# Embedding lookup, feature fusion, attention, FFN and top-weight token routing

A Trainium2 kernel in raw Bass, and a series of changes to it. Each change is traced through the code, then its result is given.

The kernel runs 32 groups of four sequences, 128 tokens each, with tokens on the partitions. Pool gathers table rows into two alternating `G` buffers, PE does the transposes and matmuls into eight PSUM banks, ACT and DVE move results out of PSUM, and SP issues the remaining DMAs. Every engine runs the same software pipeline: step `i` handles groups `i + 3` down to `i - 2` at different stages, with integer steps at both ends and a `Fori` of two steps per turn between them. Counting semaphores order the engines: `wait` asks for `g * per + k`, and `ends` issues a wait only when the group is an integer. Towards the end, the 63 largest routing weights of each sequence scale `Y`, which is added into `R` and stored.

## The inputs

The reference program's inputs, by name, type and shape:

~~~text
x: int32 [128, 128]
L0_tok_emb_table: float32 [25001, 64]
L0_tok_geo_table: float32 [25001, 64]
L0_tok_visit_table: float32 [25001, 24]
L0_tok_w_item: float32 [64, 64]
L0_tok_b_item: float32 [64]
L0_tok_w_geo: float32 [64, 64]
L0_tok_b_geo: float32 [64]
L0_tok_w_visit: float32 [24, 64]
L0_tok_b_visit: float32 [64]
L0_tok_w_fuse: float32 [192, 64]
L0_tok_b_fuse: float32 [64]
L0_tok_ln_gamma: float32 [64]
L0_tok_ln_beta: float32 [64]
L0_attn_Wq: float32 [64, 64]
L0_attn_bq: float32 [64]
L0_attn_Wk: float32 [64, 64]
L0_attn_bk: float32 [64]
L0_attn_Wv: float32 [64, 64]
L0_attn_bv: float32 [64]
L0_attn_Wo: float32 [64, 64]
L0_attn_bo: float32 [64]
L0_ffn_attention_mask: float32 [8, 1, 1, 1024]
L0_ffn_wr: float32 [64, 1]
L0_ffn_br: float32 [1]
L0_ffn_w1: float32 [64, 256]
L0_ffn_b1: float32 [256]
L0_ffn_w2: float32 [256, 64]
L0_ffn_b2: float32 [64]
~~~

## The kernel

This version passes the check below. Parts that the changes do not touch are left out, as marked.

~~~python
from contextlib import ExitStack
import concourse.bass as bass
from concourse import mybir
F32 = mybir.dt.float32
F32R = mybir.dt.float32r
BF16 = mybir.dt.bfloat16
I32 = mybir.dt.int32
ALU = mybir.AluOpType
ACT = mybir.ActivationFunctionType
AX = mybir.AxisListType.X
P = 128
D = 64
VD = 24
FEAT = 2 * D + VD
HEADS = 4
HD = D // HEADS
VC = 32
HID = 4 * D
GB = 4
NG = P // GB
GT = GB * P
ROW = P // HEADS
KEEP = P // 2 - 1
LN_EPS = 1e-5
SCALE = HD ** -0.5
LOWEST = -3.0e38
FIRST = 4
TAIL = P - GB * 4
PARTS = ((0, TAIL), (TAIL, P))
DVE_SUMS = ((0, 16), (16, 8), (24, 8), (32, 8), (40, 8), (48, 8), (TAIL, 8), (P - GB, GB))
POOL_SUMS = ((56, 8), (64, 8), (72, 8), (80, 8), (88, 8), (96, 8), (104, 8), (TAIL + 8, 4))
ACT_SCALES = (1, 2, 3)
STORES = "PPPDDPPPPDDDDPDD"
_COLS = [
# ... lines 35 to 44 left out
PACKED = _at
def build(nc, ids, table, turned, packed, out):
    with ExitStack() as ctx:
        def sb(name, shape, dt=F32):
            return ctx.enter_context(nc.sbuf_tensor(name, shape, dt))
        def sem(name):
            return ctx.enter_context(nc.semaphore(name))
# ... lines 52 to 63 left out
        R = sb("R", [P, P, D])
        Y = sb("Y", [P, P, D])
        W = sb("W", [P, P])
        idx = [sb(f"idx{p}", [P, GB], I32) for p in range(2)]
        G = [sb(f"G{p}", [P, GB + 1, FEAT]) for p in range(2)]
# ... lines 69 to 90 left out
        V = [sb(f"V{p}", [P, GB, HEADS, VC]) for p in range(2)]
# ... lines 92 to 113 left out
        psum = ctx.enter_context(nc.psum_tensor("psum", [P, 8, 512], F32))
# ... lines 115 to 121 left out
        S = {n: sem(n) for n in (
# ... lines 123 to 142 left out
        passed = sem("passed")
        def wait(eng, name, per, g, k=None, alone=False):
            k = per if k is None else k
            if type(g) is int:
                if g < 0:
                    return
                if g >= NG:
                    g, k = NG - 1, per
            eng.wait_ge(S[name], g * per + k)
            if alone and type(g) is not int:
                eng.sem_inc(passed, 1)
        def ends(eng, name, per, g, k=None, alone=False):
            if type(g) is int:
                wait(eng, name, per, g, k, alone)
        def on(g):
            return type(g) is not int or 0 <= g < NG
        def of(tile, g):
            return tile[:, bass.ds(g * GB, GB)]
        def pipeline(eng, step, ahead=2):
            turns = (NG - ahead - FIRST) // 2
            for i in range(-2, FIRST):
                step(i, i % 2, i // 2)
            with eng.Fori(0, turns) as t:
                for odd in range(2):
                    step(t * 2 + (FIRST + odd), odd, t + FIRST // 2)
            for i in range(FIRST + 2 * turns, NG - 2):
                step(i, i % 2, i // 2)
        def late(i):
            return type(i) is int and i >= NG
        def filling(i):
            return type(i) is int and i < 0
        def ffn_bank(d):
            return 1 if late(d + 1) else 6
        Q_BANKS, K_BANKS = (3, 4), (1, 2)
        def two_banks(banks, part=0):
            first, last = banks
            return psum[:, first:last + 1, part * 2 * P:(part + 1) * 2 * P]
        def by_row(tile):
            return tile.rearrange("p (r n) -> p r n", r=2)
        def slot(s):
            at = s % 2 * 2 + s // 2
            return slice(at * P, (at + 1) * P), at
        def wo_bank(e):
            return bank[3] if late(e + 1) else bank[6]
        def items(tile):
            apart = 2 * FEAT + D
            pairs = tile.rearrange("p b f -> p (b f)")[:, 0:2 * apart].rearrange(
                "p (j r) -> p j r", j=2)
            return pairs[:, :, 0:2 * FEAT].rearrange("p j (b f) -> p j b f", b=2)[:, :, :, 0:D]
        def in_pairs(tile):
            return tile[:, :, :].rearrange("p (j b) d -> p j b d", j=2)
        block = ctx.enter_context(nc.Block())
        @block.sync
        def _(sp):
            sp.dma_start(ids_sb[:, :], ids).then_inc(ids_in, 16)
            sp.dma_start(wt[:, :], packed).then_inc(consts_in, 16)
            sp.wait_ge(zeros_ready, 3)
            def step(i, odd, half):
                c = i
                if on(c):
                    wait(sp, "max_t_ready", 1, c)
                    sp.dma_start(q_s[odd][HD:P:ROW, :].rearrange("h (b q) -> h b q", b=GB),
                                 max_t[:, :]).then_inc(S["max_row_in"], 16)
            pipeline(sp, step)
            step(NG - 2, 0, NG // 2 - 1)
            step(NG - 1, 1, NG // 2 - 1)
            def store(first, count):
                sp.dma_start(out[first:first + count, :, :].rearrange("b t d -> t b d"),
                             R[:, first:first + count, :]).then_inc(stored, 16)
            n_dve = n_pool = 0
            for who in STORES:
                if who == "D":
                    sp.wait_ge(summed, n_dve + 1)
                    store(*DVE_SUMS[n_dve])
                    n_dve += 1
                else:
                    sp.wait_ge(pool_summed, n_pool + 1)
                    store(*POOL_SUMS[n_pool])
                    n_pool += 1
            sp.wait_ge(stored, 16 * len(STORES))
        @block.gpsimd
        def _(pool):
            def fetch(g, par):
                wait(pool, "idx_ready", 1, g, alone=True)
                wait(pool, "gt_ready", 1, g - 2, alone=True)
                wait(pool, "gv_ready", 1, g - 2, alone=True)
                wait(pool, "u_ready", 1, g - 2, alone=True)
                for b in range(GB):
                    pool.indirect_dma_start(
                        G[par][:, b, :], None, turned if b >= 2 else table,
                        bass.IndirectOffsetOnAxis(ap=idx[par][:, b:b + 1], axis=0),
                    ).then_inc(gathered[par], 16)
            def rstd(ve, rs, src, dst, g):
                wait(pool, src, 1, g, alone=True)
                pool.tensor_tensor(rs[:, :], ve[:, :], minus_half[:, :], ALU.pow
                                   ).then_inc(S[dst], 1)
            def base(g, par):
                wait(pool, "h1_ready", 1, g - 1, alone=True)
                pool.tensor_tensor(
                    u0[:, :, :], of(valid, g).unsqueeze(2).to_broadcast([P, GB, D]),
                    b_tenth[:, :].unsqueeze(1).to_broadcast([P, GB, D]), ALU.mult
                ).then_inc(S["u0_ready"], 1)
                wait(pool, "u0_ready", 1, g, alone=True)
                pool.tensor_tensor(in_pairs(u), in_pairs(u0), items(G[par][:, :, :]), ALU.add
                                   ).then_inc(S["u_ready"], 1)
            def visit(g, par, g_half):
                pool.wait_ge(gathered[par], g_half * 64 + 64)
                wait(pool, "vt_ready", 1, g - 1, alone=True)
                pool.tensor_copy(gv[:, :, :], G[par][:, 0:GB, 2 * D:FEAT]).then_inc(S["gv_ready"], 1)
            pool.wait_ge(ids_ready, 2)
            fetch(0, 0)
            pool.memset(minus_half[:, :], -0.5)
            pool.memset(neg_max[:, :], 0.0)
            pool.memset(o[:, :, :], 0.0).then_inc(zeros_ready, 1)
            pool.wait_ge(zeros_ready, 1)
            pool.memset(o[:, :, D:D + 1], 1.0).then_inc(zeros_ready, 1)
            for p in range(2):
                pool.memset(V[p][:, :, :, HD + 1:VC], 0.0)
                last = pool.memset(V[p][:, :, :, HD:HD + 1], 1.0)
            last.then_inc(zeros_ready, 1)
            visit(0, 0, 0)
            pool.wait_ge(consts_ready, 1)
            base(0, 0)
            def add_routed(n):
                first, count = POOL_SUMS[n]
                part = slice(first, first + count)
                pool.tensor_tensor(Y[:, part, :], Y[:, part, :],
                                   coef[:, part].unsqueeze(2).to_broadcast([P, count, D]),
                                   ALU.mult).then_inc(pool_scaled, 1)
                pool.wait_ge(pool_scaled, n + 1)
                pool.tensor_tensor(R[:, part, :], R[:, part, :], Y[:, part, :], ALU.add
                                   ).then_inc(pool_summed, 1)
            def weighted(d):
                wait(pool, "x3_ready", 1, d, alone=True)
                wait(pool, "w_ready", 1, d - 1, alone=True)
                pool.tensor_tensor(xw[:, :, :], x3[:, :, :],
                                   w["wr"].unsqueeze(1).to_broadcast([P, GB, D]), ALU.mult
                                   ).then_inc(S["xw_ready"], 1)
            def add_x3(d):
                wait(pool, "x3_ready", 1, d, alone=True)
                pool.tensor_tensor(of(R, d), of(R, d), x3[:, :, :], ALU.add
                                   ).then_inc(S["r_ready"], 1)
            def step(i, odd, half):
                a, d, nxt = i + 2, i - 2, i + 3
                if on(d):
                    rstd(ve3, rs3, "ve3_ready", "rs3_ready", d)
                if on(nxt):
                    fetch(nxt, 1 - odd)
                if on(a):
                    rstd(ve1, rs1, "ve1_ready", "rs1_ready", a)
                if on(nxt):
                    visit(nxt, 1 - odd, half + 1 + odd)
                if on(d):
                    weighted(d)
                if on(d):
                    add_x3(d)
                if on(nxt):
                    base(nxt, 1 - odd)
                if on(a):
                    rstd(ve2, rs2, "ve2_ready", "rs2_ready", a)
            pipeline(pool, step, ahead=3)
            rstd(ve3, rs3, "ve3_ready", "rs3_ready", NG - 4)
            weighted(NG - 4)
            add_x3(NG - 4)
            rstd(ve3, rs3, "ve3_ready", "rs3_ready", NG - 3)
            weighted(NG - 3)
            add_x3(NG - 3)
# ... lines 310 to 328 left out
        def _(act):
            def scale_routed(n):
                act.wait_ge(coef_ready, 1)
                wait(act, "y_ready", 1, TAIL // GB - 1)
                first, count = DVE_SUMS[n]
                for q in range(first, first + count):
                    last = act.activation(Y[:, q, :], Y[:, q, :], ACT.Copy, scale=coef[:, q:q + 1])
                last.then_inc(act_scaled, 1)
            act.wait_ge(consts_ready, 1)
            act.wait_ge(zeros_ready, 3)
            act.activation(table_for[0:1, 2:3], ident[0:1, 0:1], ACT.Gelu)
            def exponentials(c, h):
                ends(act, "pv_ready", 1, c - 1)
                wait(act, "st_ready", HEADS, c, h + 1)
                act.activation(prob[:, :, h, :], bank[h].rearrange("p (b q) -> p b q", b=GB),
                               ACT.Exp, scale=SCALE).then_inc(S["prob_ready"], 1)
            def hidden(d, m):
                ends(act, "f2_ready", 1, d - 1)
                wait(act, "f1_ready", 4, d)
                act.activation(by_row(hid[:, m, :]), two_banks((ffn_bank(d), ffn_bank(d) + 1), m),
                               ACT.Gelu_apprx_tanh, bias=w["b_1"][:, m:m + 1]
                               ).then_inc(S["hid_ready"], 1)
            def gathered_out(a):
                wait(act, "gt_ready", 1, a)
                act.activation(ig_in[:, :], bank[4][:, :], ACT.Copy).then_inc(S["gt_out"], 1)
            def visits_out(a):
                wait(act, "vt_ready", 1, a)
                act.activation(vi_in[0:GB * VD, :], bank[5][0:GB * VD, 0:P], ACT.Copy
                               ).then_inc(S["vt_out"], 1)
            def item_geo(a):
                wait(act, "ig_ready", 1, a)
                act.activation(by_row(cat[:, :]), two_banks((6, 7)), ACT.Gelu, bias=w["b_ig"]
                               ).then_inc(S["cat_ready"], 1)
            def visit(a):
                wait(act, "vi_ready", 1, a)
                act.activation(catv[:, :], bank[4][:, 0:2 * P], ACT.Gelu, bias=w["b_vi"]
                               ).then_inc(S["catv_ready"], 1)
            def values_out(e):
                wait(act, "pv_ready", 1, e)
                act.activation(pv_t[:, :], bank[5][:, :], ACT.Copy
                               ).then_inc(S["pvt_out"], 1)
            def x2_out(b):
                wait(act, "xt_ready", 1, b)
                ends(act, "v_ready", 1, b - 1)
                act.activation(x2t[:, :], bank[4][:, 0:2 * P], ACT.Copy).then_inc(S["x2t_ready"], 1)
            def fuse(a):
                wait(act, "fu_ready", 1, a)
                ends(act, "ft_ready", 1, a - 1)
                act.activation(fused[:, :], bank[6][:, 0:2 * P], ACT.Gelu, bias=w["b_fu"]
                               ).then_inc(S["fused_ready"], 1)
            def maxima_out(c):
                wait(act, "mt_ready", 1, c)
                ends(act, "max_row_in", 16, c - 1)
                act.activation(max_t[:, :], bank[0][0:GB * HEADS, 0:P], ACT.Copy
                               ).then_inc(S["max_t_ready"], 1)
            def x3_out(d):
                wait(act, "x3t_ready", 1, d)
                act.activation(x3t[:, :], bank[ffn_bank(d) + 1][:, 0:2 * P], ACT.Copy
                               ).then_inc(S["x3t_out"], 1)
            def load_for_ffn():
                act.activation(table_for[0:1, 0:1], ident[0:1, 0:1], ACT.Gelu_apprx_tanh)
            def queries_out(b, odd):
                wait(act, "q_ready", 2, b)
                ends(act, "st_ready", HEADS, b - 2)
                act.activation(by_row(q_s[1 - odd][:, :]), two_banks(Q_BANKS),
                               ACT.Identity, bias=w["b_q"]).then_inc(S["qs_ready"], 1)
            def load_for_exp():
                act.activation(table_for[0:1, 1:2], ident[0:1, 0:1], ACT.Exp)
            def step(i, odd, half):
                a, b, c, e, d = i + 2, i + 1, i, i - 1, i - 2
                if on(e):
                    exponentials(e, 2)
                if on(e):
                    exponentials(e, 3)
                if on(e):
                    exponentials(e, 0)
                if on(e):
                    exponentials(e, 1)
                if on(a):
                    gathered_out(a)
                if on(a):
                    visits_out(a)
                if on(a):
                    item_geo(a)
                if on(a):
                    visit(a)
                if on(e):
                    values_out(e)
                if on(b):
                    x2_out(b)
                if on(a):
                    fuse(a)
                if on(c):
                    maxima_out(c)
                if on(d):
                    x3_out(d)
                if on(d):
                    load_for_ffn()
                if on(b):
                    queries_out(b, odd)
                if on(d):
                    hidden(d, 0)
                if on(d):
                    hidden(d, 1)
            pipeline(act, step)
            exponentials(NG - 3, 2)
            exponentials(NG - 3, 3)
            exponentials(NG - 3, 0)
            exponentials(NG - 3, 1)
# ... lines 438 to 441 left out
            load_for_ffn()
            queries_out(NG - 1, 0)
            hidden(NG - 4, 0)
            hidden(NG - 4, 1)
# ... lines 446 to 469 left out
            hidden(NG - 1, 1)
            scale_routed(3)
        @block.vector
        def _(dve):
            dve.wait_ge(ids_in, 16)
            dve.tensor_scalar(idx_all[:, :], ids_sb[:, :], 0, 25000, ALU.max, ALU.min
                              ).then_inc(ids_ready, 1)
            dve.tensor_scalar(valid[:, :], ids_sb[:, :], 0, None, ALU.not_equal
                              ).then_inc(ids_ready, 1)
            dve.wait_ge(ids_ready, 2)
            dve.tensor_copy(idx[0][:, :], of(idx_all, 0)).then_inc(S["idx_ready"], 1)
            dve.memset(ones[:, :], 1.0)
            dve.wait_ge(consts_in, 16)
            dve.tensor_copy(wo_part[:, 0, :], w["w_o"])
            dve.tensor_copy(ident_bf[:, :], ident)
            dve.tensor_scalar(g_tenth[:, :], w["gamma"], 0.1, None, ALU.mult)
            dve.tensor_scalar(b_tenth[:, :], w["beta"], 0.1, None, ALU.mult
                              ).then_inc(vector_step, 1)
            dve.wait_ge(vector_step, 1)
            dve.tensor_tensor(wo_rest[:, 0, :], w["w_o"], wo_part[:, 0, :], ALU.subtract
                              ).then_inc(vector_step, 1)
            dve.wait_ge(vector_step, 2)
            dve.tensor_copy(wo_part[:, 1, :], wo_rest[:, 0, :]).then_inc(vector_step, 1)
            dve.wait_ge(vector_step, 3)
            dve.tensor_tensor(wo_rest[:, 1, :], wo_rest[:, 0, :], wo_part[:, 1, :], ALU.subtract
                              ).then_inc(vector_step, 1)
            dve.wait_ge(vector_step, 4)
            dve.tensor_copy(wo_part[:, 2, :], wo_rest[:, 1, :]).then_inc(consts_ready, 1)
            setup_steps = 4
            dve.wait_ge(consts_ready, 1)
            dve.wait_ge(zeros_ready, 3)
            def stats(src, st, done, g):
                for b in range(GB):
                    last = dve.bn_stats(st[:, b, :], src(b))
                last.then_inc(S[done], 1)
            def means(st, mv, st_done, mv_done, g):
                wait(dve, st_done, 1, g, alone=True)
                for b in range(GB):
                    last = dve.bn_aggr(mv[:, b, :], st[:, b, :])
                last.then_inc(S[mv_done], 1)
            def variances(mv, ve, mv_done, ve_done, g):
                wait(dve, mv_done, 1, g)
                dve.tensor_scalar(ve[:, :], mv[:, :, 1], LN_EPS, None, ALU.add
                                  ).then_inc(S[ve_done], 1)
            def over_features(column):
                return column.unsqueeze(2).to_broadcast([P, GB, D])
            def center(dst, src, mv, done, g):
                wait(dve, "mv" + done[1:], 1, g)
                dve.tensor_tensor(dst[:, :, :], src, over_features(mv[:, :, 0]), ALU.subtract
                                  ).then_inc(S[done], 1)
            def scale(dst, src, rs, done):
                dve.tensor_tensor(dst[:, :, :], src[:, :, :], over_features(rs[:, :]), ALU.mult
                                  ).then_inc(S[done], 1)
            def kept(g):
                return lambda s: R[:, bass.ds(g * GB + s, 1), :].rearrange("p b d -> p (b d)")
            ft = bank[5][:, 0:GB * D].rearrange("p (b d) -> p b d", b=GB)
            n = [setup_steps]
            def done(ins):
                n[0] += 1
                ins.then_inc(vector_step, 1)
                dve.wait_ge(vector_step, n[0])
            def take_weights(part):
                rows = slice(0, PARTS[part][1] - PARTS[part][0])
                dve.wait_ge(wT_ready, part + 1)
                done(dve.tensor_scalar(wt_rank[rows, :], bank[4 * (1 - part)][rows, 0:P],
                                       w["br"][rows, :], None, ALU.add))
            def rounds(part, r0, r1):
                rows = slice(0, PARTS[part][1] - PARTS[part][0])
                for r in range(r0, r1):
                    src = left if r else wt_rank
                    done(dve.max(top[rows, :], src[rows, :]))
                    done(dve.match_replace(left[rows, :], top[rows, :], src[rows, :], LOWEST))
            def select(part):
                rows = slice(0, PARTS[part][1] - PARTS[part][0])
                done(dve.max(top[rows, :], left[rows, :]))
                done(dve.memset(top[rows, KEEP % 8:8], LOWEST))
                done(dve.match_replace(left[rows, :], top[rows, :], left[rows, :], LOWEST))
                dve.scalar_tensor_tensor(coef_t[rows, :], left[rows, :], LOWEST, wt_rank[rows, :],
                                         ALU.is_equal, ALU.mult).then_inc(coefT_ready, 1)
            def take_coef(part):
                dve.wait_ge(cT_ready, part + 1)
                first, end = PARTS[part]
                dve.tensor_copy(coef[:, first:end], bank[4][:, 0:end - first]
                                ).then_inc(coef_ready, 1)
                dve.wait_ge(coef_ready, part + 1)
            def add_routed(n):
                first, count = DVE_SUMS[n]
                part = slice(first, first + count)
                if n in ACT_SCALES:
                    dve.wait_ge(act_scaled, ACT_SCALES.index(n) + 1)
                else:
                    dve.tensor_tensor(Y[:, part, :], Y[:, part, :],
                                      coef[:, part].unsqueeze(2).to_broadcast([P, count, D]),
                                      ALU.mult).then_inc(scaled, 1)
                    dve.wait_ge(scaled, n + 1 - sum(m < n for m in ACT_SCALES))
                dve.tensor_tensor(R[:, part, :], R[:, part, :], Y[:, part, :], ALU.add
                                  ).then_inc(summed, 1)
            def ffn_out(d):
                wait(dve, "f2_ready", 1, d)
                dve.tensor_tensor(
                    of(Y, d), bank[ffn_bank(d) + 1][:, 0:GB * D].rearrange("p (b d) -> p b d", b=GB),
                    w["b2"].unsqueeze(1).to_broadcast([P, GB, D]), ALU.add
                ).then_inc(S["y_ready"], 1)
            def residual(d):
                wait(dve, "wo_ready", 1, d)
                dve.tensor_tensor(of(R, d), of(R, d),
                                  wo_bank(d)[:, 0:GB * D].rearrange("p (b d) -> p b d", b=GB),
                                  ALU.add).then_inc(S["h2_ready"], 1)
            def maxima(c, heads):
                for h in heads:
                    wait(dve, "s_ready", HEADS, c, h + 1)
                    dve.tensor_reduce(neg_max[:, GB * h:GB * h + GB],
                                      bank[h].rearrange("p (b k) -> p b k", b=GB),
                                      AX, ALU.max, negate=True).then_inc(S["max_ready"], 1)
            pv = bank[5][:, :].rearrange("p (b h d) -> p b h d", b=GB, h=HEADS)
            def next_indices(n, odd):
                dve.tensor_copy(idx[1 - odd][:, :], of(idx_all, n)
                                ).then_inc(S["idx_ready"], 1)
            def norm2(b):
                wait(dve, "rs2_ready", 1, b)
                ends(dve, "xt_ready", 1, b - 1)
                wait(dve, "c2_ready", 1, b)
                scale(x2, c2, rs2, "x2_ready")
            def norm3(d):
                wait(dve, "rs3_ready", 1, d)
                ends(dve, "r_ready", 1, d - 1)
                ends(dve, "x3t_ready", 1, d - 1)
                wait(dve, "c3_ready", 1, d)
                scale(x3, c3, rs3, "x3_ready")
            def sums(e):
                wait(dve, "pb_ready", 1, e)
                dve.reciprocal(rsum[:, :, :], pv[:, :, :, HD]).then_inc(S["rsum_ready"], 1)
            def divide(e):
                wait(dve, "rsum_ready", 1, e)
# ... lines 604 to 608 left out
            def keys_out(b, odd):
                wait(dve, "k_ready", 2, b)
                ends(dve, "st_ready", HEADS, b - 2)
                dve.tensor_scalar(by_row(k_s[1 - odd][:, :]), two_banks(K_BANKS), w["b_k"],
                                  None, ALU.add).then_inc(S["ks_ready"], 1)
            def attention_out(e):
                wait(dve, "ot_ready", 1, e)
                dve.tensor_copy(o_t[:, :], bank[0][:, 0:2 * P].bitcast(BF16)
                                ).then_inc(S["o_t_ready"], 1)
            def with_gamma(a):
                wait(dve, "c1_ready", 1, a)
                dve.tensor_tensor(t1[:, :, :], c1[:, :, :],
                                  g_tenth[:, :].unsqueeze(1).to_broadcast([P, GB, D]), ALU.mult
                                  ).then_inc(S["t1_ready"], 1)
            def v_out(b, odd):
                wait(dve, "v_ready", 1, b)
                ends(dve, "pv_ready", 1, b - 2)
                dve.tensor_tensor(
                    V[1 - odd][:, :, :, 0:HD],
                    bank[4][:, 0:GB * D].rearrange("p (b h d) -> p b h d", b=GB, h=HEADS),
                    w["bv"].rearrange("p (h d) -> p h d", h=HEADS).unsqueeze(1).to_broadcast(
                        [P, GB, HEADS, HD]), ALU.add).then_inc(S["v_out"], 1)
            def masked(a):
                wait(dve, "t1_ready", 1, a, alone=True)
                ends(dve, "u_ready", 1, a)
                wait(dve, "rs1_ready", 1, a, alone=True)
                dve.tensor_tensor(rm1[:, :], rs1[:, :], of(valid, a), ALU.mult
                                  ).then_inc(S["rm1_ready"], 1)
            def norm1(a):
                wait(dve, "rm1_ready", 1, a, alone=True)
                scale(s1, t1, rm1, "s1_ready")
            def rows(a):
                wait(dve, "s1_ready", 1, a)
                dve.tensor_tensor(of(R, a), s1[:, :, :], u[:, :, :], ALU.add
                                  ).then_inc(S["h1_ready"], 1)
            def sums3(e):
                wait(dve, "h2_ready", 1, e, alone=True)
                stats(kept(e), st3, "st3_ready", e)
            def route(d):
                wait(dve, "xw_ready", 1, d)
                dve.tensor_reduce(of(W, d), xw[:, :, :], AX, ALU.add
                                  ).then_inc(S["w_ready"], 1)
            def step(i, odd, half):
                a, b, c, e, d = i + 2, i + 1, i, i - 1, i - 2
                if on(i + 3):
                    next_indices(i + 3, odd)
                if on(d):
                    center(c3, of(R, d), mv3, "c3_ready", d)
                if on(b):
                    norm2(b)
                if on(d):
                    norm3(d)
                if on(c):
                    maxima(c, (1,))
# ... lines 663 to 670 left out
                if on(a):
                    wait(dve, "ft_ready", 1, a, alone=True)
                    stats(lambda s: ft[:, s, :], st1, "st1_ready", a)
                if on(a):
# ... lines 675 to 693 left out
                if on(a):
                    wait(dve, "h1_ready", 1, a, alone=True)
                    stats(kept(a), st2, "st2_ready", a)
                if on(e):
# ... lines 698 to 767 left out
            take_weights(1)
            rounds(1, 0, KEEP // 8)
            select(1)
            ffn_out(NG - 1)
# ... lines 772 to 780 left out
        @block.tensor
        def _(pe):
            mm = nc.tensor.matmul
            def keep_busy(columns):
                mm(bank[0][:, 0:columns], ident, wt[:, 0:columns], start=True, stop=True)
            pe.wait_ge(consts_in, 16)
            for n in range(3):
                keep_busy(4 * P)
            pe.wait_ge(consts_ready, 1)
            pe.wait_ge(zeros_ready, 3)
            def attention_t(e):
                wait(pe, "o_ready", 1, e)
                wait(pe, "max_t_ready", 1, e + 1)
                for s in range(GB):
                    last = mm(bank[0][:, s * D:(s + 1) * D].bitcast(BF16),
                              o[:, s, :], ident_bf[:, :], start=True, stop=True,
                              is_transpose=True)
                last.then_inc(S["ot_ready"], 1)
            def project(e):
# ... lines 800 to 810 left out
            def ffn_second(d):
                wait(pe, "hid_ready", 2, d)
                for s in range(GB):
                    for m in range(2):
                        last = mm(bank[ffn_bank(d) + 1][:, s * D:(s + 1) * D],
                                  hid[:, m, slot(s)[0]], w["w_2"][:, m * D:(m + 1) * D],
                                  start=(m == 0), stop=(m == 1))
                last.then_inc(S["f2_ready"], 1)
            def weights_t(part):
                first, end = PARTS[part]
                wait(pe, "w_ready", 1, end // GB - 1)
                wait(pe, "v_out", 1, NG - 2 + part)
                mm(bank[4 * (1 - part)][0:end - first, 0:P], W[:, first:end], ident,
                   start=True, stop=True, is_transpose=True).then_inc(wT_ready, 1)
            def coefficients(part):
                rows = slice(0, PARTS[part][1] - PARTS[part][0])
                pe.wait_ge(coefT_ready, part + 1)
                mm(bank[4][:, rows], coef_t[rows, :], ident[rows, rows],
                   start=True, stop=True, is_transpose=True).then_inc(cT_ready, 1)
# ... lines 830 to 836 left out
            def values_back(e):
                wait(pe, "pvt_out", 1, e)
                for s in range(GB):
                    last = mm(bank[5][:, s * P:(s + 1) * P], pv_t[:, s * P:(s + 1) * P], ident,
                              start=True, stop=True, is_transpose=True)
                last.then_inc(S["pb_ready"], 1)
            def scores_t(odd, at):
                tok = slice(at * P, (at + 1) * P)
                for h in range(HEADS):
# ... lines 846 to 848 left out
                    if at == GB - 1:
                        last.then_inc(S["st_ready"], 1)
            def gathered_t(a, odd, half):
                pe.wait_ge(gathered[odd], (half + 1) * 64 + 64)
                wait(pe, "v_out", 1, a - 2)
                for s in range(GB):
                    last = mm(bank[4][:, s * P:(s + 1) * P], G[odd][:, s, 0:2 * D], ident,
                              start=True, stop=True, is_transpose=True)
                last.then_inc(S["gt_ready"], 1)
            def visits_t(a):
                wait(pe, "gv_ready", 1, a)
                wait(pe, "c1_ready", 1, a - 1)
                mm(bank[5][0:GB * VD, 0:P], gv[:, :, :].rearrange("p b d -> p (b d)"), ident,
                   start=True, stop=True, is_transpose=True).then_inc(S["vt_ready"], 1)
            def scores(c, odd):
                wait(pe, "ks_ready", 1, c)
                wait(pe, "qs_ready", 1, c)
                wait(pe, "prob_ready", HEADS, c - 1)
                for at in range(GB):
                    tok = slice(at * P, (at + 1) * P)
                    for h in range(HEADS):
                        rows = slice(ROW * h, ROW * h + ROW)
                        last = mm(bank[h][:, tok], q_s[odd][rows, tok], k_s[odd][rows, tok],
                                  start=True, stop=True, tile_position=(ROW * h, 0))
                        if at == GB - 1:
                            last.then_inc(S["s_ready"], 1)
            def item_geo(a):
                wait(pe, "gt_out", 1, a, alone=True)
                wait(pe, "h2_ready", 1, a - 4, alone=True)
                wait(pe, "y_ready", 1, a - 5, alone=True)
                for n in range(2):
                    for r in range(2):
                        rows = slice(r * D, r * D + D)
                        m = (n + r) % 2
                        last = mm(bank[6 + n][m * D:(m + 1) * D, 0:2 * P], w["w_ig"][rows, m * D:(m + 1) * D],
                                  ig_in[rows, n * 2 * P:(n + 1) * 2 * P], start=True, stop=True,
                                  tile_position=(r * D, m * D))
                last.then_inc(S["ig_ready"], 1)
            def visit(a):
                wait(pe, "vt_out", 1, a)
                for n in range(2):
                    last = mm(bank[4][:, n * P:(n + 1) * P],
                              w["w_vi"][0:GB * VD, n * P:(n + 1) * P], vi_in[0:GB * VD, :],
                              start=True, stop=True)
                last.then_inc(S["vi_ready"], 1)
            def values_of(e, odd):
                ends(pe, "prob_ready", GB, e)
                ends(pe, "v_out", 1, e)
                wait(pe, "vt_out", 1, e + 3)
                values(odd)
# ... lines 899 to 907 left out
            def x2_t(b):
                wait(pe, "x2_ready", 1, b)
                ends(pe, "catv_ready", 1, b + 1)
                for j in range(2):
                    last = mm(bank[4][:, j * P:(j + 1) * P],
                              x2[:, 2 * j:2 * j + 2, :].rearrange("p r d -> p (r d)"),
                              ident, start=True, stop=True, is_transpose=True)
                last.then_inc(S["xt_ready"], 1)
            def x3_t(d):
                wait(pe, "x3_ready", 1, d)
                ends(pe, "cat_ready", 1, d + 4)
                for j in range(2):
                    last = mm(bank[ffn_bank(d) + 1][:, j * P:(j + 1) * P],
                              x3[:, 2 * j:2 * j + 2, :].rearrange("p r d -> p (r d)"),
                              ident, start=True, stop=True, is_transpose=True)
                last.then_inc(S["x3t_ready"], 1)
            def maxima_t(c):
                wait(pe, "max_ready", GB, c)
                mm(bank[0][:, 0:P], neg_max[:, :], ident, start=True, stop=True,
                   is_transpose=True).then_inc(S["mt_ready"], 1)
            def queries(b):
                wait(pe, "x2t_ready", 1, b)
                ends(pe, "max_ready", GB, b - 1)
                for r in range(2):
                    rows = slice(r * D, r * D + D)
                    mm(bank[Q_BANKS[r]][:, 0:2 * P], w["w_q"][rows, :], x2t[rows, :],
                       start=True, stop=True, tile_position=(r * D, 0)
                       ).then_inc(S["q_ready"], 1)
            def keys(b):
                ends(pe, "max_ready", GB, b - 1)
                for r in range(2):
                    rows = slice(r * D, r * D + D)
                    mm(bank[K_BANKS[r]][:, 0:2 * P], w["w_k"][rows, :], x2t[rows, :],
                       start=True, stop=True, tile_position=(r * D, 0)
                       ).then_inc(S["k_ready"], 1)
            def fused_t(a):
                wait(pe, "fused_ready", 1, a)
                wait(pe, "o_ready", 1, a - 3)
                for n in range(2):
                    last = mm(bank[5][:, n * P:(n + 1) * P], fused[:, n * P:(n + 1) * P],
                              ident, start=True, stop=True, is_transpose=True)
                last.then_inc(S["ft_ready"], 1)
            def ffn_first(d):
                wait(pe, "x3t_out", 1, d)
                ends(pe, "fused_ready", 1, d + 4)
                for m in range(2):
                    for r in range(2):
                        rows = slice(r * D, r * D + D)
                        mm(bank[ffn_bank(d) + r][:, m * 2 * P:(m + 1) * 2 * P],
                           w["w_1"][rows, m * P:(m + 1) * P], x3t[rows, :],
                           start=True, stop=True, tile_position=(r * D, 0)
                           ).then_inc(S["f1_ready"], 1)
            def scores_back(c, odd):
                wait(pe, "max_row_in", 16, c)
                wait(pe, "o_t_ready", 1, c - 1)
                wait(pe, "qs_ready", 1, c + 1)
                wait(pe, "ks_ready", 1, c + 1)
                for at in range(GB):
                    scores_t(odd, at)
# ... lines 967 to 972 left out
            def step(i, odd, half):
                a, b, c, e, d = i + 2, i + 1, i, i - 1, i - 2
                if on(a):
                    gathered_t(a, odd, half)
                if on(a):
                    visits_t(a)
                if filling(i):
                    keep_busy(2 * P)
                if on(c):
                    scores(c, odd)
                if on(a):
                    item_geo(a)
                if on(a):
                    visit(a)
                if filling(i):
                    keep_busy(2 * P)
                if on(e):
                    values_of(e, odd)
                if on(a):
                    fuse(a)
                if filling(i):
                    keep_busy(2 * P)
                if on(b):
                    x2_t(b)
                if on(e):
                    values_back(e)
                if on(d):
                    x3_t(d)
                if on(c):
                    maxima_t(c)
                if on(b):
                    queries(b)
                if on(b):
                    keys(b)
                if on(e):
                    attention_t(e)
                if on(a):
                    fused_t(a)
                if filling(i):
                    keep_busy(2 * P)
                if on(d):
                    ffn_first(d)
                if on(c):
                    scores_back(c, odd)
                if on(b):
                    v_product(b)
                if on(e):
                    project(e)
                if on(d):
                    ffn_second(d)
            pipeline(pe, step)
            scores(NG - 2, 0)
            wait(pe, "c1_ready", 1, NG - 1)
            values_of(NG - 3, 0)
            weights_t(0)
            x2_t(NG - 1)
            values_back(NG - 3)
            x3_t(NG - 4)
            maxima_t(NG - 2)
            queries(NG - 1)
            keys(NG - 1)
            attention_t(NG - 3)
            ffn_first(NG - 4)
            scores_back(NG - 2, 0)
            v_product(NG - 1)
# ... lines 1038 to 1041 left out
            values_of(NG - 2, 1)
            ffn_first(NG - 3)
            values_back(NG - 2)
            maxima_t(NG - 1)
# ... lines 1046 to 1062 left out
def kernel(x, L0_tok_emb_table, L0_tok_geo_table, L0_tok_visit_table, L0_tok_w_item,
# ... lines 1064 to 1072 left out
    def per_head(wt):
        wide = np.zeros((wt.shape[0], HEADS, ROW), np.float32)
        wide[:, :, :HD] = wt.reshape(wt.shape[0], HEADS, HD)
        return wide.reshape(wt.shape[0], P)
# ... lines 1077 to 1110 left out
    args = [nc.dram_tensor(n, a.shape, mybir.dt.from_np(a.dtype), kind="ExternalInput").ap()
            for n, a in arrays.items()]
    out = nc.dram_tensor("out", (P, P, D), F32, kind="ExternalOutput").ap()
# ... lines 1114 to 1117 left out
~~~

## The check

Each version is built for the chip and then run in the instruction-level simulator with its race detector on. The run must end, and the outputs must be finite and agree with the reference within bounds. A version can fail by a data race (a PSUM bank conflict among them), a semaphore race, a deadlock, NaN or inf, wrong values, a read of memory that it has not written, or a refusal by the build. The simulator fills memory that was never written with NaN and refuses most reads of bytes that still belong to an earlier tile.

## Change 1, to the kernel above

~~~diff
--- before.py
+++ after.py
@@ -169,6 +169,8 @@
                 step(i, i % 2, i // 2)
         def late(i):
             return type(i) is int and i >= NG
+        def starting(i):
+            return type(i) is int and i < FIRST
         def filling(i):
             return type(i) is int and i < 0
         def ffn_bank(d):
@@ -290,12 +292,12 @@
                     fetch(nxt, 1 - odd)
                 if on(a):
                     rstd(ve1, rs1, "ve1_ready", "rs1_ready", a)
+                if on(d):
+                    weighted(d)
+                if on(d):
+                    add_x3(d)
                 if on(nxt):
                     visit(nxt, 1 - odd, half + 1 + odd)
-                if on(d):
-                    weighted(d)
-                if on(d):
-                    add_x3(d)
                 if on(nxt):
                     base(nxt, 1 - odd)
                 if on(a):
@@ -408,9 +410,11 @@
                     gathered_out(a)
                 if on(a):
                     visits_out(a)
+                if on(a) and not starting(i):
+                    visit(a)
                 if on(a):
                     item_geo(a)
-                if on(a):
+                if on(a) and starting(i):
                     visit(a)
                 if on(e):
                     values_out(e)
@@ -422,10 +426,10 @@
                     maxima_out(c)
                 if on(d):
                     x3_out(d)
-                if on(d):
-                    load_for_ffn()
                 if on(b):
                     queries_out(b, odd)
+                if on(d):
+                    load_for_ffn()
                 if on(d):
                     hidden(d, 0)
                 if on(d):
@@ -980,9 +984,11 @@
                     keep_busy(2 * P)
                 if on(c):
                     scores(c, odd)
+                if on(a) and not starting(i):
+                    visit(a)
                 if on(a):
                     item_geo(a)
-                if on(a):
+                if on(a) and starting(i):
                     visit(a)
                 if filling(i):
                     keep_busy(2 * P)
@@ -1004,6 +1010,8 @@
                     queries(b)
                 if on(b):
                     keys(b)
+                if on(d):
+                    ffn_first(d)
                 if on(e):
                     attention_t(e)
                 if on(a):
~~~

The change moves Pool's weighted and add_x3 ahead of visit, reorders visit against item_geo on ACT and PE past the starting steps, swaps queries_out with load_for_ffn, and adds an ffn_first call after keys. Two things are to be checked: whether PE's visit overwrites bank[4] only after ACT's gathered_out has read it, and whether f1_ready rises by four per group, as hidden counts.

Past the starting steps PE issues `gathered_t(a)`, `visits_t(a)`, `scores(c, odd)` and then `visit(a)`, which waits on `vt_out`. ACT issues `gathered_out(a)` ahead of `visits_out(a)`, and the latter raises `vt_out`. ScalarE's queue is strict FIFO, as the Trainium skill states in "PSUM — Partial Sum Buffer", so the copy out of `bank[4]` is over when PE overwrites it. This place holds.

`ffn_first(d)` issues four matmuls, each with `.then_inc(S["f1_ready"], 1)`. The diff adds a call after `keys(b)`, and the call behind `fused_t(a)` stays, so `f1_ready` rises by eight for each group whose `ffn_first` runs in a step.

At i = 2, d is 0 and `ffn_bank(0)` is 6. `hidden(0, 0)` waits for `f1_ready` 4, the end of the first call, and reads banks 6 and 7. The second call finds its `x3t_out` and `fused_ready` counts already met and writes both banks again. Neither side waits for the other, so PE's write and ACT's read of bank 6 are unordered. On the chip such a collision can corrupt the read.

Verdict: it fails with a data race.

Result: the version failed with a data race.

~~~text
PsumBankConflict: PSUM bank conflict (core 0): Activation READ(psum) and the earlier PE WRITE(psum) both use PSUM bank 6, partitions 0-31, and nothing orders them: the earlier instruction is PE instruction #273 and engine Activation is only synchronized with PE instructions through #264. Two engines may not access one 2048-byte PSUM bank within the same 32-partition quadrant at the same time, reads included and whether or not their bytes overlap (here partitions 0-127 on PE and 0-127 on Activation): the bank is one single-ported RAM per partition and the hardware does not arbitrate. On trn2 the NEFF runs to completion and NRT reports TRAINIUM_NC_ERROR_TYPE_PSUM_COLLISION (NRT_EXEC_COMPLETED_WITH_ERR, code 1004), a colliding read can return corrupted data and a colliding Activation or DVE write is mostly dropped; measured for every pairing of a PE write, an Activation read or write and a DVE read or write in one block, clean across quadrants and across banks. Order the two with a semaphore wait, or put them on different banks. (neuron-cc's scheduler fences such pairs, in a pass concourse does not run; Tile serializes the accesses to each PSUM bank.)
[cut]
~~~

## Change 2, to the kernel above

~~~diff
--- before.py
+++ after.py
@@ -169,6 +169,8 @@
                 step(i, i % 2, i // 2)
         def late(i):
             return type(i) is int and i >= NG
+        def starting(i):
+            return type(i) is int and i < FIRST
         def filling(i):
             return type(i) is int and i < 0
         def ffn_bank(d):
@@ -297,6 +299,8 @@
                 if on(d):
                     add_x3(d)
                 if on(nxt):
+                    visit(nxt, 1 - odd, half + 1 + odd)
+                if on(nxt):
                     base(nxt, 1 - odd)
                 if on(a):
                     rstd(ve2, rs2, "ve2_ready", "rs2_ready", a)
@@ -408,9 +412,11 @@
                     gathered_out(a)
                 if on(a):
                     visits_out(a)
+                if on(a) and not starting(i):
+                    visit(a)
                 if on(a):
                     item_geo(a)
-                if on(a):
+                if on(a) and starting(i):
                     visit(a)
                 if on(e):
                     values_out(e)
@@ -422,10 +428,10 @@
                     maxima_out(c)
                 if on(d):
                     x3_out(d)
-                if on(d):
-                    load_for_ffn()
                 if on(b):
                     queries_out(b, odd)
+                if on(d):
+                    load_for_ffn()
                 if on(d):
                     hidden(d, 0)
                 if on(d):
@@ -980,9 +986,11 @@
                     keep_busy(2 * P)
                 if on(c):
                     scores(c, odd)
+                if on(a) and not starting(i):
+                    visit(a)
                 if on(a):
                     item_geo(a)
-                if on(a):
+                if on(a) and starting(i):
                     visit(a)
                 if filling(i):
                     keep_busy(2 * P)
@@ -1004,14 +1012,14 @@
                     queries(b)
                 if on(b):
                     keys(b)
+                if on(d):
+                    ffn_first(d)
                 if on(e):
                     attention_t(e)
                 if on(a):
                     fused_t(a)
                 if filling(i):
                     keep_busy(2 * P)
-                if on(d):
-                    ffn_first(d)
                 if on(c):
                     scores_back(c, odd)
                 if on(b):
~~~

The change adds a visit call after add_x3 on Pool, puts visit before item_geo on ACT and PE past the starting steps, swaps queries_out with load_for_ffn, and moves ffn_first ahead of attention_t. Two things are to be checked: whether gv_ready rises by one per group, as visits_t and fetch count, and whether ffn_first finds its ffn_bank(d) banks free.

Each `visit` on Pool ends in a copy into `gv` with `.then_inc(S["gv_ready"], 1)`. The call ahead of `weighted(d)` stays and the diff adds another behind `add_x3(d)`, so a step raises `gv_ready` by two. At i = -2, nxt is 1 and d is off, so the two copies for group 1 follow each other. Both wait for `gathered[1]` 64 and `vt_ready` 1, raised by the gather and by PE's transpose of group 0. Neither count depends on the first copy, so the second write of `gv` is unordered against it: a data race.

The copies carry the same bytes, so that overlap alone spares a chip. The count does not: group 0 gives one and group 1 two, so `visits_t(2)`, which wants three, no longer needs group 2's copy. It is issued at i = 0, after the race.

`ffn_first(d)` moves across `attention_t(e)` on `bank[0]` and `fused_t(a)` on `bank[5]`. Its `x3t_out` wait still follows ACT's reads of banks 6 and 7, and PE's `item_geo(a)`, earlier in the step, has waited for DVE's through `h2_ready` and `y_ready`, so those are free.

Verdict: it fails with a data race.

Result: the version failed with a data race.

~~~text
RaceCondition: Single-core race (core 0)
WRITE(gv) without proper synchronization with prior op WRITE(gv) which is Pool instruction #26, but this WRITE is only synchronized with Pool instructions through #19.
Prior Instruction I-165 :  PL TensorCopy wait:S[vt_ready]>=1 out=[dt.float32@gv_set:[[96, 128], [1, 96]]] in=[dt.float32@G1_set+128:[[760, 128], [152, 4], [1, 24]]]  update:S[gv_ready]++1
Current Instruction I-168 :  PL TensorCopy wait:S[vt_ready]>=1 out=[dt.float32@gv_set:[[96, 128], [1, 96]]] in=[dt.float32@G1_set+128:[[760, 128], [152, 4], [1, 24]]]  update:S[gv_ready]++1
~~~

## Change 3, to the kernel above

This one passes the check and is taken as given; a later change starts from it.

~~~diff
--- before.py
+++ after.py
@@ -542,10 +542,19 @@
             def select(part):
                 rows = slice(0, PARTS[part][1] - PARTS[part][0])
                 done(dve.max(top[rows, :], left[rows, :]))
-                done(dve.memset(top[rows, KEEP % 8:8], LOWEST))
-                done(dve.match_replace(left[rows, :], top[rows, :], left[rows, :], LOWEST))
-                dve.scalar_tensor_tensor(coef_t[rows, :], left[rows, :], LOWEST, wt_rank[rows, :],
-                                         ALU.is_equal, ALU.mult).then_inc(coefT_ready, 1)
+                least = top[rows, KEEP % 8 - 1:KEEP % 8]
+                dve.tensor_scalar(over[rows, :], wt_rank[rows, :], least, None, ALU.is_gt)
+                done(dve.tensor_scalar(equal[rows, :], wt_rank[rows, :], least, None,
+                                       ALU.is_equal))
+                dve.tensor_reduce(room[rows, :], over[rows, :], AX, ALU.add, negate=True)
+                done(dve.tensor_tensor_scan(order[rows, :], ones[rows, :],
+                                            equal[rows, :], 0.0, ALU.mult, ALU.add))
+                done(dve.tensor_scalar(room[rows, :], room[rows, :], float(KEEP), None, ALU.add))
+                done(dve.scalar_tensor_tensor(order[rows, :], order[rows, :], room[rows, :],
+                                              equal[rows, :], ALU.is_le, ALU.mult))
+                done(dve.tensor_tensor(order[rows, :], order[rows, :], over[rows, :], ALU.add))
+                dve.tensor_tensor(coef_t[rows, :], order[rows, :], wt_rank[rows, :], ALU.mult
+                                  ).then_inc(coefT_ready, 1)
             def take_coef(part):
                 dve.wait_ge(cT_ready, part + 1)
                 first, end = PARTS[part]
@@ -1022,9 +1031,8 @@
                     ffn_second(d)
             pipeline(pe, step)
             scores(NG - 2, 0)
-            wait(pe, "c1_ready", 1, NG - 1)
+            weights_t(0)
             values_of(NG - 3, 0)
-            weights_t(0)
             x2_t(NG - 1)
             values_back(NG - 3)
             x3_t(NG - 4)
~~~

## Change 4, on top of change 3

~~~diff
--- before.py
+++ after.py
@@ -196,7 +196,7 @@
         def _(sp):
             sp.dma_start(ids_sb[:, :], ids).then_inc(ids_in, 16)
             sp.dma_start(wt[:, :], packed).then_inc(consts_in, 16)
-            sp.wait_ge(zeros_ready, 3)
+            sp.wait_ge(zeros_ready, 2)
             def step(i, odd, half):
                 c = i
                 if on(c):
@@ -223,14 +223,17 @@
         @block.gpsimd
         def _(pool):
             def fetch(g, par):
-                wait(pool, "idx_ready", 1, g, alone=True)
+                wait(pool, "idx_ready", 1, g - 3, alone=True)
                 wait(pool, "gt_ready", 1, g - 2, alone=True)
                 wait(pool, "gv_ready", 1, g - 2, alone=True)
                 wait(pool, "u_ready", 1, g - 2, alone=True)
+                gather(idx[par], 0, par)
+            def gather(indices, first, par):
                 for b in range(GB):
                     pool.indirect_dma_start(
                         G[par][:, b, :], None, turned if b >= 2 else table,
-                        bass.IndirectOffsetOnAxis(ap=idx[par][:, b:b + 1], axis=0),
+                        bass.IndirectOffsetOnAxis(
+                            ap=indices[:, first + b:first + b + 1], axis=0),
                     ).then_inc(gathered[par], 16)
             def rstd(ve, rs, src, dst, g):
                 wait(pool, src, 1, g, alone=True)
@@ -250,19 +253,14 @@
                 wait(pool, "vt_ready", 1, g - 1, alone=True)
                 pool.tensor_copy(gv[:, :, :], G[par][:, 0:GB, 2 * D:FEAT]).then_inc(S["gv_ready"], 1)
             pool.wait_ge(ids_ready, 2)
-            fetch(0, 0)
-            pool.memset(minus_half[:, :], -0.5)
-            pool.memset(neg_max[:, :], 0.0)
-            pool.memset(o[:, :, :], 0.0).then_inc(zeros_ready, 1)
-            pool.wait_ge(zeros_ready, 1)
-            pool.memset(o[:, :, D:D + 1], 1.0).then_inc(zeros_ready, 1)
-            for p in range(2):
-                pool.memset(V[p][:, :, :, HD + 1:VC], 0.0)
-                last = pool.memset(V[p][:, :, :, HD:HD + 1], 1.0)
-            last.then_inc(zeros_ready, 1)
+            gather(idx_all, 0, 0)
+            gather(idx_all, GB, 1)
             visit(0, 0, 0)
             pool.wait_ge(consts_ready, 1)
             base(0, 0)
+            wait(pool, "gt_ready", 1, 0)
+            wait(pool, "u_ready", 1, 0)
+            gather(idx_all, 2 * GB, 0)
             def add_routed(n):
                 first, count = POOL_SUMS[n]
                 part = slice(first, first + count)
@@ -286,7 +284,7 @@
                 a, d, nxt = i + 2, i - 2, i + 3
                 if on(d):
                     rstd(ve3, rs3, "ve3_ready", "rs3_ready", d)
-                if on(nxt):
+                if on(nxt) and not filling(i):
                     fetch(nxt, 1 - odd)
                 if on(a):
                     rstd(ve1, rs1, "ve1_ready", "rs1_ready", a)
@@ -335,7 +333,6 @@
                     last = act.activation(Y[:, q, :], Y[:, q, :], ACT.Copy, scale=coef[:, q:q + 1])
                 last.then_inc(act_scaled, 1)
             act.wait_ge(consts_ready, 1)
-            act.wait_ge(zeros_ready, 3)
             act.activation(table_for[0:1, 2:3], ident[0:1, 0:1], ACT.Gelu)
             def exponentials(c, h):
                 ends(act, "pv_ready", 1, c - 1)
@@ -476,9 +473,15 @@
                               ).then_inc(ids_ready, 1)
             dve.tensor_scalar(valid[:, :], ids_sb[:, :], 0, None, ALU.not_equal
                               ).then_inc(ids_ready, 1)
-            dve.wait_ge(ids_ready, 2)
-            dve.tensor_copy(idx[0][:, :], of(idx_all, 0)).then_inc(S["idx_ready"], 1)
             dve.memset(ones[:, :], 1.0)
+            dve.memset(minus_half[:, :], -0.5)
+            dve.memset(neg_max[:, :], 0.0)
+            dve.memset(o[:, :, :], 0.0).then_inc(zeros_ready, 1)
+            for p in range(2):
+                dve.memset(V[p][:, :, :, HD + 1:VC], 0.0)
+                dve.memset(V[p][:, :, :, HD:HD + 1], 1.0)
+            dve.wait_ge(zeros_ready, 1)
+            dve.memset(o[:, :, D:D + 1], 1.0).then_inc(zeros_ready, 1)
             dve.wait_ge(consts_in, 16)
             dve.tensor_copy(wo_part[:, 0, :], w["w_o"])
             dve.tensor_copy(ident_bf[:, :], ident)
@@ -497,7 +500,7 @@
             dve.tensor_copy(wo_part[:, 2, :], wo_rest[:, 1, :]).then_inc(consts_ready, 1)
             setup_steps = 4
             dve.wait_ge(consts_ready, 1)
-            dve.wait_ge(zeros_ready, 3)
+            dve.wait_ge(zeros_ready, 2)
             def stats(src, st, done, g):
                 for b in range(GB):
                     last = dve.bn_stats(st[:, b, :], src(b))
@@ -659,7 +662,7 @@
                                   ).then_inc(S["w_ready"], 1)
             def step(i, odd, half):
                 a, b, c, e, d = i + 2, i + 1, i, i - 1, i - 2
-                if on(i + 3):
+                if on(i + 3) and not filling(i):
                     next_indices(i + 3, odd)
                 if on(d):
                     center(c3, of(R, d), mv3, "c3_ready", d)
@@ -796,7 +799,7 @@
             for n in range(3):
                 keep_busy(4 * P)
             pe.wait_ge(consts_ready, 1)
-            pe.wait_ge(zeros_ready, 3)
+            pe.wait_ge(zeros_ready, 2)
             def attention_t(e):
                 wait(pe, "o_ready", 1, e)
                 wait(pe, "max_t_ready", 1, e + 1)
~~~

The change moves the setup memsets from Pool to DVE, gathers the first three groups straight from idx_all, and starts fetch and next_indices at step 0 with zeros_ready ending at 2. Two things are to be checked: whether every reader of group 0 in G[0] finishes before its refill, and whether each memset of minus_half, neg_max, o and V is ordered before its first use.

Group 0 in `G[0]` has three readers: PE's `gathered_t(0)`, which raises `gt_ready`, Pool's `visit(0, 0, 0)`, which copies into `gv`, and the add in `base(0, 0)`, which raises `u_ready`. Ahead of `gather(idx_all, 2 * GB, 0)` Pool waits for `gt_ready` 1 and `u_ready` 1. The `gv` copy precedes the add, and each Q7 core works through its own 16 partitions in order, so the add's completion covers it. The refill comes after all three. It takes `gathered[0]` to 128, the count that group 2's `visit` awaits; `fetch` begins with group 3, in `G[1]`.

On DVE every moved memset stands ahead of `dve.memset(o[:, :, D:D + 1], 1.0)`, which waits for `zeros_ready` 1, since it overlaps `o`, and raises the second count. VectorE's queue is strict FIFO, so 2 covers them all. SP, PE and DVE wait for 2, ahead of PE's reads and DVE's later writes. ACT drops its wait, but its printed lines name none of the four tensors. Pool's first use of `minus_half` waits for `ve1_ready` 1, raised by DVE behind its own wait for 2.

Verdict: it passes the check.

Result: the version passed the check.

## Change 5, on top of change 4

~~~diff
--- before.py
+++ after.py
@@ -284,7 +284,7 @@
                 a, d, nxt = i + 2, i - 2, i + 3
                 if on(d):
                     rstd(ve3, rs3, "ve3_ready", "rs3_ready", d)
-                if on(nxt) and not filling(i):
+                if on(nxt):
                     fetch(nxt, 1 - odd)
                 if on(a):
                     rstd(ve1, rs1, "ve1_ready", "rs1_ready", a)
~~~

The change drops the filling(i) condition from Pool's fetch call in step, so that fetch also runs in the two filling steps. Two things are to be checked: whether idx[par] holds written indices for the group at each fetch, and whether gathered[par] rises by 64 once per group, so that visit and gathered_t wait for the right data.

In the version it starts from, `next_indices` fills `idx[1 - odd]`, and DVE calls it under `if on(i + 3) and not filling(i):`. The first call, at i = 0, writes group 3's indices into `idx[1]`. With the condition gone on Pool, step i = -2 has nxt = 1 and calls `fetch(1, 1)`. Its wait on `idx_ready` is for group -2 and the other three are for group -1, so all four return at `if g < 0:`. `gather(idx[par], 0, par)` then reads four columns of `idx[1]`.

DVE cannot have filled them. Its step -2 waits for `h1_ready` 1, which needs `masked(0)` and so `rs1_ready` 1, and Pool issues that `rstd` behind this `fetch`. The gather reads memory that was never written.

The counts are a second fault. `gather(idx_all, GB, 1)` gives `gathered[1]` 64 and this extra fetch 128, which is what group 3's `visit` awaits at i = 0. The unwritten indices are read two steps earlier.

Verdict: it reads memory that it has not written, or goes out of bounds.

Result: the version read memory that it had not written, or went out of bounds.

~~~text
RuntimeError: Attempt to read data for sbuf tensor idx1 (id: 20) accessed memory that's uninitialized
~~~

## Change 6, on top of change 4

~~~diff
--- before.py
+++ after.py
@@ -259,7 +259,6 @@
             pool.wait_ge(consts_ready, 1)
             base(0, 0)
             wait(pool, "gt_ready", 1, 0)
-            wait(pool, "u_ready", 1, 0)
             gather(idx_all, 2 * GB, 0)
             def add_routed(n):
                 first, count = POOL_SUMS[n]
~~~

The change removes Pool's wait on u_ready for group 0 before gather(idx_all, 2 * GB, 0). Two things are to be checked: whether the read of G[0] by base(0, 0) is complete before the gather's DMAs write G[0], and whether PE's transposes and Pool's copy into gv have finished reading G[0] by then.

`base(0, 0)` issues two Pool instructions. The first writes `u0`; the second, behind a wait for `u0_ready` 1, reads `items(G[par][:, :, :])` from `G[0]` and raises `u_ready`. With the line gone, Pool waits only for `gt_ready` 1 and then issues `gather(idx_all, 2 * GB, 0)`, whose DMAs write rows 0 to 3 of `G[0]`.

The count `gt_ready` is raised by PE, which has waited for nothing behind Pool's add, so it says nothing of that add. Queue order does not help: the Trainium skill, "GPSIMD Engine Reference", says that consecutive Pool instructions are no barrier between the eight Q7 cores, each starting the next when its own share is done. No wait of Pool's keeps the write of group 2's rows behind the add. The write of `G[0]` is unordered against that read: a data race.

The other readers are finished. `gt_ready` 1 follows PE's four transposes, and the copy into `gv` precedes the `u0` instruction, whose completion on all cores Pool has awaited.

Verdict: it fails with a data race.

Result: the version failed with a data race.

~~~text
RaceCondition: Single-core race (core 0)
WRITE(G0) without proper synchronization with prior op READ(G0) which is Pool instruction #16, but this WRITE is only synchronized with Pool instructions through #15. The current op is SDMA packets on SWDGE queue 0 (qPoolDynamic) engines 0,1,2,3,4,5,6,7,8,9,10,11,12,13,14,15 (#8 on engine 0).
Prior Instruction I-149 :  PL TensorTensor wait:S[u0_ready]>=1 out=[dt.float32@u_set:[[256, 128], [1, 256]]] in=[dt.float32@u0_set:[[256, 128], [1, 256]], dt.float32@G0_set:[[760, 128], [368, 2], [152, 2], [1, 64]]] op=AluOpType.add  update:S[u_ready]++1
[cut]
~~~

## Change 7, to the kernel above

This one passes the check and is taken as given; later changes start from it.

~~~diff
--- before.py
+++ after.py
@@ -169,6 +169,8 @@
                 step(i, i % 2, i // 2)
         def late(i):
             return type(i) is int and i >= NG
+        def starting(i):
+            return type(i) is int and i < FIRST
         def filling(i):
             return type(i) is int and i < 0
         def ffn_bank(d):
@@ -290,12 +292,12 @@
                     fetch(nxt, 1 - odd)
                 if on(a):
                     rstd(ve1, rs1, "ve1_ready", "rs1_ready", a)
+                if on(d):
+                    weighted(d)
+                if on(d):
+                    add_x3(d)
                 if on(nxt):
                     visit(nxt, 1 - odd, half + 1 + odd)
-                if on(d):
-                    weighted(d)
-                if on(d):
-                    add_x3(d)
                 if on(nxt):
                     base(nxt, 1 - odd)
                 if on(a):
@@ -408,9 +410,11 @@
                     gathered_out(a)
                 if on(a):
                     visits_out(a)
+                if on(a) and not starting(i):
+                    visit(a)
                 if on(a):
                     item_geo(a)
-                if on(a):
+                if on(a) and starting(i):
                     visit(a)
                 if on(e):
                     values_out(e)
@@ -422,10 +426,10 @@
                     maxima_out(c)
                 if on(d):
                     x3_out(d)
-                if on(d):
-                    load_for_ffn()
                 if on(b):
                     queries_out(b, odd)
+                if on(d):
+                    load_for_ffn()
                 if on(d):
                     hidden(d, 0)
                 if on(d):
@@ -980,9 +984,11 @@
                     keep_busy(2 * P)
                 if on(c):
                     scores(c, odd)
+                if on(a) and not starting(i):
+                    visit(a)
                 if on(a):
                     item_geo(a)
-                if on(a):
+                if on(a) and starting(i):
                     visit(a)
                 if filling(i):
                     keep_busy(2 * P)
@@ -1004,14 +1010,14 @@
                     queries(b)
                 if on(b):
                     keys(b)
+                if on(d):
+                    ffn_first(d)
                 if on(e):
                     attention_t(e)
                 if on(a):
                     fused_t(a)
                 if filling(i):
                     keep_busy(2 * P)
-                if on(d):
-                    ffn_first(d)
                 if on(c):
                     scores_back(c, odd)
                 if on(b):
~~~

## Change 8, on top of change 7

~~~diff
--- before.py
+++ after.py
@@ -162,7 +162,7 @@
             turns = (NG - ahead - FIRST) // 2
             for i in range(-2, FIRST):
                 step(i, i % 2, i // 2)
-            with eng.Fori(0, turns) as t:
+            for t in range(turns):
                 for odd in range(2):
                     step(t * 2 + (FIRST + odd), odd, t + FIRST // 2)
             for i in range(FIRST + 2 * turns, NG - 2):
@@ -410,7 +410,7 @@
                     gathered_out(a)
                 if on(a):
                     visits_out(a)
-                if on(a) and not starting(i):
+                if on(a):
                     visit(a)
                 if on(a):
                     item_geo(a)
@@ -1010,14 +1010,14 @@
                     queries(b)
                 if on(b):
                     keys(b)
-                if on(d):
-                    ffn_first(d)
                 if on(e):
                     attention_t(e)
                 if on(a):
                     fused_t(a)
                 if filling(i):
                     keep_busy(2 * P)
+                if on(d):
+                    ffn_first(d)
                 if on(c):
                     scores_back(c, odd)
                 if on(b):
~~~

The change replaces Fori in pipeline with a Python range, drops the starting condition from ACT's earlier visit call, and moves ffn_first back behind fused_t. Two things are to be checked: whether the waits that ends issues for integer groups in the unrolled turns can all be met, and whether ACT's visit runs once per group in the starting steps, so that catv_ready keeps its count.

With a Python range the steps from 4 on receive integers, so `ends` issues its waits there, at the same distances as in steps 2 and 3. Most name a group handled in an earlier step, such as `f2_ready` of d - 1 or `st_ready` of b - 2. The rest, such as `catv_ready` of b + 1 in `x2_t`, are raised in the same step, ahead of anything the raising engine takes from the waiting call. They can be met.

On ACT the first `visit(a)` now needs only `on(a)`, while the line `if on(a) and starting(i):` still calls it behind `item_geo(a)`. At i = -2, a is 0 and both calls write all of `catv` after `vi_ready` 1, which PE raises once in its `visit(0)`. The `item_geo(0)` between them waits on PE's `ig_ready`, issued before that. No awaited count depends on the first write of `catv`, so the second is an unordered write: a data race.

`catv_ready` also rises by two per starting group, so `x2_t(0)`, wanting 2 at i = -1, no longer waits for group 1's read. The double write comes a step earlier.

Verdict: it fails with a data race.

Result: the version failed with a data race.

~~~text
RaceCondition: Single-core race (core 0)
WRITE(catv) without proper synchronization with prior op WRITE(catv) which is Activation instruction #4, but this WRITE is only synchronized with Activation instructions through #3.
Prior Instruction I-1282 : ACT Activation wait:S[vi_ready]>=1 out=[dt.float32@catv_set:[[256, 128], [1, 256]]] in=[dt.float32@psum_set+2048:[[4096, 128], [1, 256]], dt.float32@wt_set+1858:[[1864, 128], [1, 1]], 1, 0] func=ActivationFunctionType.Gelu  update:S[catv_ready]++1
Current Instruction I-1286 : ACT Activation wait:S[vi_ready]>=1 out=[dt.float32@catv_set:[[256, 128], [1, 256]]] in=[dt.float32@psum_set+2048:[[4096, 128], [1, 256]], dt.float32@wt_set+1858:[[1864, 128], [1, 1]], 1, 0] func=ActivationFunctionType.Gelu  update:S[catv_ready]++1
~~~
